# First version of the fused attention, post-norm and gated-FFN layer kernel, with five hand-synchronised engine streams and split float32r matmuls

A Trainium2 kernel in raw Bass, reviewed for correctness before it was run.

## The reference

~~~python
import numpy as np
import jax
import jax.numpy as jnp
def _softmax(x, axis=-1):
    return jax.nn.softmax(x, axis=axis)
def _gelu(x):
    return jax.nn.gelu(x, approximate=True)
def _silu(x):
    return jax.nn.silu(x)
def _sigmoid(x):
    return jax.nn.sigmoid(x)
def _layernorm(x, axis=-1, eps=1e-05):
    m = jnp.mean(x, axis=axis, keepdims=True)
    v = jnp.var(x, axis=axis, keepdims=True)
    return (x - m) / jnp.sqrt(v + eps)
def _scatter_add(tgt, idx, src, axis=0):
    return tgt.at[idx].add(src)
def _segment_sum(src, seg, n):
    return jax.ops.segment_sum(src, seg, n)
kernel_name = 'mk_seq_postln_d1_jaxref_r8_c81600'
def setup_inputs(seed: int=0):
    np.random.seed(seed)
    _w = jnp.asarray
    def _L0_attn_setup():
        import jax, jax.numpy as jnp
        import numpy as np
        B, N = (2, 256)
        H, R = (8, 64)
        IN_DIM, OUT_DIM = (64, 64)
        D = IN_DIM + OUT_DIM
        INIT = 1.0
        key = jax.random.key(seed)
        k1, k2, k3, k4 = jax.random.split(key, 4)
        x = jax.random.normal(k1, (B, N, D), dtype=jnp.float32)
        Wq = jax.random.normal(k2, (H * R, D), dtype=jnp.float32) * (INIT / np.sqrt(H * R * D))
        Wk = jax.random.normal(k3, (H * R, D), dtype=jnp.float32) * (INIT / np.sqrt(H * R * D))
        Wv = jax.random.normal(k4, (H * D, D), dtype=jnp.float32) * (INIT / np.sqrt(H * D * D))
        Wk = Wk.at[:, -1].set(0.0)
        rows = np.arange(1, H + 1) * D - 1
        Wv = Wv.at[rows, :IN_DIM].set(0.0)
        return {'x': x, 'Wq': Wq, 'Wk': Wk, 'Wv': Wv}
    _L0_attn_in = _L0_attn_setup()
    def _L0_ffn_setup():
        import jax, jax.numpy as jnp
        import numpy as np
        D_IN, D_HID = (128, 512)
        def _ternary(key, shape):
            return jax.random.randint(key, shape, -1, 2).astype(jnp.float32)
        def _tlin(x, w, s):
            return jnp.einsum('bsi,oi->bso', x, w) * s
        key = jax.random.key(seed)
        ks = jax.random.split(key, 12)
        inv = lambda fan: 1.0 / np.sqrt(fan).astype(np.float32)
        return {'x': jax.random.normal(ks[0], (4, 256, D_IN), dtype=jnp.float32), 'w1_w': _ternary(ks[1], (D_HID, D_IN)), 'w1_s': jax.random.uniform(ks[2], (D_HID,), dtype=jnp.float32) * inv(D_IN), 'w2_w': _ternary(ks[3], (D_HID, D_IN)), 'w2_s': jax.random.uniform(ks[4], (D_HID,), dtype=jnp.float32) * inv(D_IN), 'h1_w': _ternary(ks[5], (D_HID, D_HID)), 'h1_s': jax.random.uniform(ks[6], (D_HID,), dtype=jnp.float32) * inv(D_HID), 'h2_w': _ternary(ks[7], (D_HID, D_HID)), 'h2_s': jax.random.uniform(ks[8], (D_HID,), dtype=jnp.float32) * inv(D_HID), 'w3_w': _ternary(ks[9], (D_IN, D_HID)), 'w3_s': jax.random.uniform(ks[10], (D_IN,), dtype=jnp.float32) * inv(D_HID)}
    _L0_ffn_in = _L0_ffn_setup()
    _d = {'L0_attn_x': _L0_attn_in['x'], 'L0_attn_Wq': _L0_attn_in['Wq'], 'L0_attn_Wk': _L0_attn_in['Wk'], 'L0_attn_Wv': _L0_attn_in['Wv'], 'L0_ffn_w1_w': _L0_ffn_in['w1_w'], 'L0_ffn_w1_s': _L0_ffn_in['w1_s'], 'L0_ffn_w2_w': _L0_ffn_in['w2_w'], 'L0_ffn_w2_s': _L0_ffn_in['w2_s'], 'L0_ffn_h1_w': _L0_ffn_in['h1_w'], 'L0_ffn_h1_s': _L0_ffn_in['h1_s'], 'L0_ffn_h2_w': _L0_ffn_in['h2_w'], 'L0_ffn_h2_s': _L0_ffn_in['h2_s'], 'L0_ffn_w3_w': _L0_ffn_in['w3_w'], 'L0_ffn_w3_s': _L0_ffn_in['w3_s']}
    _x0 = _d['L0_attn_x']
    _d['L0_attn_x'] = jax.random.normal(jax.random.fold_in(jax.random.key(seed), 1), (32, 256, 128), dtype=_x0.dtype)
    del _x0
    return _d
def reference(L0_attn_x, L0_attn_Wq, L0_attn_Wk, L0_attn_Wv, L0_ffn_w1_w, L0_ffn_w1_s, L0_ffn_w2_w, L0_ffn_w2_s, L0_ffn_h1_w, L0_ffn_h1_s, L0_ffn_h2_w, L0_ffn_h2_s, L0_ffn_w3_w, L0_ffn_w3_s):
    def _L0_attn_ref(x, Wq, Wk, Wv):
        import jax, jax.numpy as jnp
        import numpy as np
        B, N = (2, 256)
        H, R = (8, 64)
        IN_DIM, OUT_DIM = (64, 64)
        D = IN_DIM + OUT_DIM
        INIT = 1.0
        b, n, d = x.shape
        Q = (x @ Wq.T).reshape(b, n, H, R)
        K = (x @ Wk.T).reshape(b, n, H, R)
        V = (x @ Wv.T).reshape(b, n, H, d)
        attn = jnp.einsum('bnhr,bmhr->bhnm', Q, K)
        attn = jax.nn.softmax(attn, axis=-1)
        out = jnp.einsum('bhnm,bmhd->bnd', attn, V)
        return out
    def _L0_ffn_ref(x, w1_w, w1_s, w2_w, w2_s, h1_w, h1_s, h2_w, h2_s, w3_w, w3_s):
        import jax, jax.numpy as jnp
        import numpy as np
        D_IN, D_HID = (128, 512)
        def _ternary(key, shape):
            return jax.random.randint(key, shape, -1, 2).astype(jnp.float32)
        def _tlin(x, w, s):
            return jnp.einsum('bsi,oi->bso', x, w) * s
        h = jax.nn.silu(_tlin(x, w1_w, w1_s)) * _tlin(x, w2_w, w2_s)
        h = jax.nn.gelu(_tlin(h, h1_w, h1_s), approximate=False)
        h = jax.nn.gelu(_tlin(h, h2_w, h2_s), approximate=False)
        return _tlin(h, w3_w, w3_s)
    x = L0_attn_x
    x = _layernorm(x + _L0_attn_ref(x, L0_attn_Wq, L0_attn_Wk, L0_attn_Wv), axis=-1)
    x = _layernorm(x + _L0_ffn_ref(x, L0_ffn_w1_w, L0_ffn_w1_s, L0_ffn_w2_w, L0_ffn_w2_s, L0_ffn_h1_w, L0_ffn_h1_s, L0_ffn_h2_w, L0_ffn_h2_s, L0_ffn_w3_w, L0_ffn_w3_s), axis=-1)
    return x
_drawn_inputs = setup_inputs
def setup_inputs(seed=0):
    import zlib
    import numpy as np
    out = dict(_drawn_inputs(seed))
    spreads = {}
    factors = {'L0_attn_Wq': 8.0,
     'L0_attn_Wk': 8.0,
     'L0_attn_Wv': 8.0,
     'L0_ffn_w1_w': 8.0,
     'L0_ffn_w1_s': 8.0,
     'L0_ffn_w2_w': 8.0,
     'L0_ffn_w2_s': 8.0,
     'L0_ffn_h1_w': 8.0,
     'L0_ffn_h1_s': 8.0,
     'L0_ffn_h2_w': 8.0,
     'L0_ffn_h2_s': 8.0,
     'L0_ffn_w3_w': 8.0,
     'L0_ffn_w3_s': 8.0}
    for name, (base, spread) in spreads.items():
        noise = np.random.default_rng([zlib.crc32(name.encode()), seed]).standard_normal(out[name].shape)
        drawn = base * np.exp(spread * noise) if base else spread * noise
        out[name] = jnp.asarray(drawn.astype(out[name].dtype))
    for name, factor in factors.items():
        out[name] = (out[name] * factor).astype(out[name].dtype)
    return out
~~~

## The kernel

A first version; none has passed the check yet.

The kernel computes the whole layer for 32 sequences, two at a time. It folds Wq and Wk into one matrix per head and runs the FFN of pair i-1 in slots of pair i's attention loop. Each fp32 matmul operand, outside the fold of Wq and Wk, is split into float32r hi and lo parts and multiplied in two or three passes. A run-time flag drops the weight-lo pass when the FFN weights are exact in float32r. All ordering is by counting semaphores, with the eight PSUM banks assigned by fixed tables.

~~~python
from contextlib import ExitStack
import concourse.bass as bass
from concourse import mybir
F32 = mybir.dt.float32
F32R = mybir.dt.float32r
I32 = mybir.dt.int32
ACT = mybir.ActivationFunctionType
ALU = mybir.AluOpType
AX = mybir.AxisListType
P = 128
D = 128
HID = 512
KC = HID // P
EPS = 1e-5
LEAD = 2
RING = 3
L1_SLOT, L2_SLOT, L3_SLOT, L4_SLOT = 2, 6, 10, 13
AT0_SLOT = 12
def layer_kernel(nc, x, wq, wk, wv, w1_w, w1_s, w2_w, w2_s, h1_w, h1_s, h2_w, h2_s, w3_w, w3_s, out):
    B, N, _ = x.shape
    H = wv.shape[0] // D
    R = wq.shape[0] // H
    PAIRS = B // 2
    TOK = 2 * N
    TT = TOK // P
    NT = N // P
    J = 2 * H
    VT = TT * H * D // TOK
    x_rows = x.rearrange("(i b) (t p) d -> i p (b t) d", b=2, p=P)
    out_rows = out.rearrange("(i b) (t p) d -> i p (b t) d", b=2, p=P)
    with ExitStack() as ctx:
        def sb(name, shape, dt=F32, at=None):
            return (at or ctx).enter_context(nc.sbuf_tensor(name, shape, dt))
        def sem(name):
            return ctx.enter_context(nc.semaphore(name))
        ident = sb("ident", [P, P])
        minus_half = sb("minus_half", [P, TT])
        NSC = 4 * KC + 2
        scales = sb("scales", [P, NSC])
        lo_max = sb("lo_max", [P, 8])
        lo_flag = sb("lo_flag", [P, 4])
        a_hi, a_lo = (sb(f"a_{s}", [P, H, D], F32R) for s in ("hi", "lo"))
        wv_hi, wv_lo = (sb(f"wv_{s}", [P, H * D], F32R) for s in ("hi", "lo"))
        w1_hi, w1_lo = (sb(f"w1_{s}", [P, HID], F32R) for s in ("hi", "lo"))
        w2_hi, w2_lo = (sb(f"w2_{s}", [P, HID], F32R) for s in ("hi", "lo"))
        h1_hi, h1_lo = (sb(f"h1_{s}", [P, KC, HID], F32R) for s in ("hi", "lo"))
        h2_hi, h2_lo = (sb(f"h2_{s}", [P, KC, HID], F32R) for s in ("hi", "lo"))
        w3_hi, w3_lo = (sb(f"w3_{s}", [P, KC, D], F32R) for s in ("hi", "lo"))
        with ExitStack() as early:
            wq_in = sb("wq_in", [R, H, D], at=early)
            wk_in = sb("wk_in", [R, H, D], at=early)
            wv_in = sb("wv_in", [P, H, D], at=early)
            w1_in = sb("w1_in", [P, KC, D], at=early)
            w2_in = sb("w2_in", [P, KC, D], at=early)
            h1_in = sb("h1_in", [P, KC, HID], at=early)
            h2_in = sb("h2_in", [P, KC, HID], at=early)
            w3_in = sb("w3_in", [P, HID], at=early)
            scales_in = sb("scales_in", [NSC, P], at=early)
        t_hi, t_lo = (sb(f"t_{s}", [P, H, TOK], F32R) for s in ("hi", "lo"))
        v_hi, v_lo = (sb(f"v_{s}", [P, TT, H * D], F32R) for s in ("hi", "lo"))
        prob = sb("prob", [P, RING, NT, N])
        pt_hi, pt_lo = (sb(f"pt_{s}", [P, RING, NT, N], F32R) for s in ("hi", "lo"))
        neg_max = sb("neg_max", [P, RING, NT])
        total = sb("total", [P, RING, NT])
        inv_total = sb("inv_total", [P, RING, NT])
        x_in = sb("x_in", [P, TT, D])
        res = sb("res", [P, TT, D])
        xt_hi, xt_lo = (sb(f"xt_{s}", [P, TOK], F32R) for s in ("hi", "lo"))
        at = sb("at", [P, N])
        x1 = sb("x1", [P, TT, D])
        x1t_hi, x1t_lo = (sb(f"x1t_{s}", [P, TOK], F32R) for s in ("hi", "lo"))
        silu_out = sb("silu_out", [P, 2, TOK])
        act32 = sb("act32", [P, RING, TOK])
        odd_hi, odd_lo = (sb(f"odd_{s}", [P, KC, TOK], F32R) for s in ("hi", "lo"))
        even_hi, even_lo = (sb(f"even_{s}", [P, KC, TOK], F32R) for s in ("hi", "lo"))
        yt = sb("yt", [P, TOK])
        y = sb("y", [P, TT, D])
        stats1, stats2 = (sb(f"stats{n}", [P, TT, 6]) for n in (1, 2))
        mv1, mv2 = (sb(f"mv{n}", [P, TT, 2]) for n in (1, 2))
        var_eps1, var_eps2 = (sb(f"var_eps{n}", [P, TT]) for n in (1, 2))
        rstd1, rstd2 = (sb(f"rstd{n}", [P, TT]) for n in (1, 2))
        bank = [ctx.enter_context(nc.psum_tensor(f"bank{n}", [P, 512], F32)) for n in range(8)]
        gp = bank[0:3]
        sc = bank[3:5]
        pt = bank[5:7]
        acc = bank[7]
        T_BANK = [gp[0], gp[1], sc[0], sc[1], gp[2], pt[0], gp[0], gp[1]]
        V_BANK = [pt[1], pt[0], gp[0], gp[1]] * 2
        AT_BANK = [gp[2], gp[2]]
        L1_BANK = [gp[n % 3] for n in range(2 * KC)]
        L2_BANK = [gp[2], gp[0], gp[1], gp[2]]
        L3_BANK = [gp[0], gp[1], gp[2], gp[0]]
        L4_BANK, YT_BANK, XT_BANK, X1T_BANK = gp[1], gp[0], gp[1], gp[2]
        (s_wqk, s_wv, s_wf, s_ident, s_prep_mm, s_prep_hi, s_prep_lo, s_lomax, s_flagt, s_flag,
         s_zero, s_scales_mm, s_scales, s_held) = (sem(n) for n in (
            "wqk_in", "wv_in", "wf_in", "ident_made", "prep_mm", "prep_hi", "prep_lo", "lomax_made",
            "flag_turned", "flag_made", "zeroed", "scales_mm", "scales_ready", "held"))
        s_xin, s_res, s_yfree = sem("x_in_landed"), sem("res_landed"), sem("y_free")
        s_xt_mm, s_xt_hi, s_xt_lo = sem("xt_mm"), sem("xt_hi"), sem("xt_lo")
        s_t_mm, s_t_hi, s_t_lo = sem("t_mm"), sem("t_hi"), sem("t_lo")
        s_v_mm, s_v_hi, s_v_lo = sem("v_mm"), sem("v_hi"), sem("v_lo")
        s_sc, s_max, s_exp, s_inv, s_norm = (sem(n) for n in ("scores", "max", "exp", "inv", "norm"))
        s_pt_mm, s_pt_hi, s_pt_lo, s_pv = (sem(n) for n in ("pt_mm", "pt_hi", "pt_lo", "pv"))
        s_acc, s_at, s_radd = sem("acc_copied"), sem("at_mm"), sem("res_added")
        s_ve1, s_rs1, s_x1 = sem("var_eps1"), sem("rstd1"), sem("x1_ready")
        s_st1, s_mv1, s_st2, s_mv2 = sem("stats1"), sem("mv1"), sem("stats2"), sem("mv2")
        s_x1t_mm, s_x1t_hi, s_x1t_lo = sem("x1t_mm"), sem("x1t_hi"), sem("x1t_lo")
        s_z1, s_z2, s_silu, s_gate = sem("z1"), sem("z2"), sem("silu"), sem("gate")
        s_l2, s_g2, s_l3, s_g3 = sem("l2_mm"), sem("gelu2"), sem("l3_mm"), sem("gelu3")
        s_1hi, s_1lo, s_2hi, s_2lo, s_3hi, s_3lo = (
            sem(f"l{n}_{s}") for n in (1, 2, 3) for s in ("hi", "lo"))
        s_l4, s_yt, s_yt_mm, s_yadd = sem("l4_mm"), sem("yt_ready"), sem("yt_mm"), sem("y_added")
        s_ve2, s_rs2, s_y = sem("var_eps2"), sem("rstd2"), sem("y_ready")
        block = ctx.enter_context(nc.Block())
        def steps(eng, step):
            step(0, None, False)
            with eng.Fori(1, PAIRS - 1) as i:
                step(i, i - 1, False)
            step(PAIRS - 1, PAIRS - 2, True)
            step(None, PAIRS - 1, True)
        G_FFN = 4
        PREP = [(a_hi[:, 0:4, :], a_lo[:, 0:4, :]), (a_hi[:, 4:8, :], a_lo[:, 4:8, :]),
                (wv_hi[:, 0:512], wv_lo[:, 0:512]), (wv_hi[:, 512:1024], wv_lo[:, 512:1024]),
                (w1_hi[:, :], w1_lo[:, :]), (w2_hi[:, :], w2_lo[:, :])]
        PREP += [(h1_hi[:, c, :], h1_lo[:, c, :]) for c in range(KC)]
        PREP += [(h2_hi[:, c, :], h2_lo[:, c, :]) for c in range(KC)]
        PREP += [(w3_hi[:, :, :], w3_lo[:, :, :])]
        NPREP = len(PREP)
        def hold(eng, s, value):
            eng.wait_ge(s, value)
            eng.sem_inc(s_held)
        def prep_bank(g, like):
            b = bank[g % 8][:, :]
            return b.rearrange("p (c n) -> p c n", n=D) if len(like.shape) == 3 else b
        @block.sync
        def _(sp):
            sp.dma_start(x_in[:, :, :], x_rows[0]).then_inc(s_xin, 16)
            sp.dma_start(wq_in[:, :, :], wq.rearrange("(h r) d -> r h d", h=H)).then_inc(s_wqk, 16)
            sp.dma_start(wk_in[:, :, :], wk.rearrange("(h r) d -> r h d", h=H)).then_inc(s_wqk, 16)
            sp.dma_start(wv_in[:, :, :], wv.rearrange("(h p) d -> p h d", h=H)).then_inc(s_wv, 16)
            sp.dma_start(w1_in[:, :, :], w1_w.rearrange("(c p) d -> p c d", p=P)).then_inc(s_wf, 16)
            sp.dma_start(w2_in[:, :, :], w2_w.rearrange("(c p) d -> p c d", p=P)).then_inc(s_wf, 16)
            sp.dma_start(h1_in[:, :, :], h1_w.rearrange("(c p) d -> p c d", p=P)).then_inc(s_wf, 16)
            sp.dma_start(h2_in[:, :, :], h2_w.rearrange("(c p) d -> p c d", p=P)).then_inc(s_wf, 16)
            sp.dma_start(w3_in[:, :], w3_w).then_inc(s_wf, 16)
            for n, s in enumerate((w1_s, w2_s, h1_s, h2_s)):
                sp.dma_start(scales_in[n * KC:(n + 1) * KC, :], s.rearrange("(c p) -> c p", p=P)).then_inc(s_wf, 16)
            for n in (4 * KC, 4 * KC + 1):
                sp.dma_start(scales_in[n:n + 1, :], w3_s.rearrange("(a p) -> a p", a=1)).then_inc(s_wf, 16)
            sp.dma_start(res[:, :, :], x_rows[0]).then_inc(s_res, 16)
            def step(i, f, last):
                if i is not None and not last:
                    sp.wait_ge(s_xt_mm, i + 1)
                    sp.dma_start(x_in[:, :, :], x_rows[i + 1]).then_inc(s_xin, 16)
                if f is not None:
                    if i is not None:
                        sp.wait_ge(s_x1, 2 * f + 2)
                        sp.dma_start(res[:, :, :], x_rows[i]).then_inc(s_res, 16)
                    sp.wait_ge(s_y, f + 1)
                    sp.dma_start(out_rows[f], y[:, :, :]).then_inc(s_yfree, 16)
            steps(sp, step)
            sp.wait_ge(s_yfree, 16 * (PAIRS + 1))
        @block.gpsimd
        def _(pool):
            nc.gpsimd.memset(ident[:, :], 0.0).then_inc(s_zero, 1)
            nc.gpsimd.memset(minus_half[:, :], -0.5).then_inc(s_zero, 1)
            nc.gpsimd.memset(y[:, :, :], 0.0).then_inc(s_yfree, 16)
            pool.wait_ge(s_zero, 1)
            nc.gpsimd.affine_select(out=ident[:, :], in_=ident[:, :], compare_op=ALU.not_equal, fill=1.0,
                                    base=0, pattern=[[-1, P]], channel_multiplier=1).then_inc(s_ident, 1)
            def norm(i, j):
                hold(pool, s_inv, i * J + j + 1)
                for nt in range(NT):
                    last = nc.gpsimd.tensor_scalar(prob[:, j % RING, nt, :], prob[:, j % RING, nt, :],
                                                   inv_total[:, j % RING, nt:nt + 1], None, ALU.mult)
                last.then_inc(s_norm, 1)
            def split(f, c, hi, lo, s_in, s_hi, s_lo):
                hold(pool, s_in, f * KC + c + 1)
                nc.gpsimd.tensor_copy(hi[:, c, :], act32[:, c % RING, :]).then_inc(s_hi, 1)
                if lo is not None:
                    pool.wait_ge(s_hi, f * KC + c + 1)
                    nc.gpsimd.tensor_tensor(lo[:, c, :], act32[:, c % RING, :], hi[:, c, :].bitcast(F32),
                                            ALU.subtract).then_inc(s_lo, 1)
            def layer_norm(count, first, n, src, dst, mv, var_eps, rstd, s_mv, s_ve, s_rs, s_out):
                tiles = slice(first, first + n)
                hold(pool, s_mv, (count + 1) * n)
                nc.gpsimd.tensor_scalar(var_eps[:, tiles], mv[:, tiles, 1], EPS, None,
                                        ALU.add).then_inc(s_ve, 1)
                pool.wait_ge(s_ve, count + 1)
                nc.gpsimd.tensor_tensor(rstd[:, tiles], var_eps[:, tiles], minus_half[:, tiles],
                                        ALU.pow).then_inc(s_rs, 1)
                hold(pool, s_rs, count + 1)
                for t in range(first, first + n):
                    last = nc.gpsimd.tensor_scalar(dst[:, t, :], src[:, t, :], mv[:, t, 0:1],
                                                   rstd[:, t:t + 1], ALU.subtract, ALU.mult)
                last.then_inc(s_out, 1)
            def norm1(f, b):
                layer_norm(2 * f + b, NT * b, NT, res, x1, mv1, var_eps1, rstd1, s_mv1, s_ve1, s_rs1, s_x1)
            def step(i, f, last):
                if f is not None:
                    norm1(f, 1)
                if i is not None:
                    for j in range(LEAD):
                        norm(i, j)
                for j in range(J):
                    if i is not None and j + LEAD < J:
                        norm(i, j + LEAD)
                    if f is not None:
                        if j == L1_SLOT:
                            for c in range(KC):
                                split(f, c, odd_hi, None, s_gate, s_1hi, None)
                        if j == L2_SLOT:
                            for c in range(KC):
                                split(f, c, even_hi, even_lo, s_g2, s_2hi, s_2lo)
                        if j == L3_SLOT:
                            for c in range(KC):
                                split(f, c, odd_hi, odd_lo, s_g3, s_3hi, s_3lo)
                if f is not None:
                    pool.wait_ge(s_yfree, 16 * (f + 1))
                    layer_norm(f, 0, TT, x1, y, mv2, var_eps2, rstd2, s_mv2, s_ve2, s_rs2, s_y)
                if i is not None:
                    norm1(i, 0)
            steps(pool, step)
        @block.scalar
        def _(act):
            def copy(dst, src):
                return nc.scalar.activation(dst, src, ACT.Copy)
            for g, (hi, _lo) in enumerate(PREP):
                act.wait_ge(s_prep_mm, g + 1)
                copy(hi, prep_bank(g, hi)).then_inc(s_prep_hi, 1)
            act.wait_ge(s_scales_mm, 1)
            copy(scales[:, :], acc[:, 0:NSC]).then_inc(s_scales, 1)
            act.wait_ge(s_scales, 1)
            def xt_part(i):
                act.wait_ge(s_xt_mm, i + 1)
                copy(xt_hi[:, :], XT_BANK[:, :]).then_inc(s_xt_hi, 1)
            def acc_copy(i, b):
                act.wait_ge(s_pv, i * J + (b + 1) * H)
                if b == 1:
                    act.wait_ge(s_at, 2 * i + 1)
                elif not isinstance(i, int) or i > 0:
                    act.wait_ge(s_at, 2 * i)
                copy(at[:, :], acc[:, b * N:(b + 1) * N]).then_inc(s_acc, 1)
            def exp(i, j):
                act.wait_ge(s_max, i * J + j + 1)
                if j >= RING:
                    act.wait_ge(s_pt_mm, i * J + j - RING + 1)
                for nt in range(NT):
                    last = nc.scalar.activation(prob[:, j % RING, nt, :], sc[j % 2][:, nt * N:(nt + 1) * N],
                                                ACT.Exp, bias=neg_max[:, j % RING, nt:nt + 1],
                                                accum_out=total[:, j % RING, nt:nt + 1])
                last.then_inc(s_exp, 1)
            def pt_part(i, j):
                act.wait_ge(s_pt_mm, i * J + j + 1)
                if j >= RING:
                    act.wait_ge(s_pv, i * J + j - RING + 1)
                copy(pt_hi[:, j % RING, :, :], pt[j % 2].rearrange("p (t n) -> p t n", n=N)).then_inc(s_pt_hi, 1)
            def v_part(i, v):
                act.wait_ge(s_v_mm, i * VT + v + 1)
                copy(v_hi[:, v // 2, (v % 2) * 512:(v % 2 + 1) * 512], V_BANK[v][:, :]).then_inc(s_v_hi, 1)
            def gelus(f, banks, n_scale, s_mm, s_out, s_lo):
                for c in range(KC):
                    act.wait_ge(s_mm, f * KC + c + 1)
                    if c >= RING:
                        act.wait_ge(s_lo, f * KC + c - RING + 1)
                    nc.scalar.activation(act32[:, c % RING, :], banks[c][:, :], ACT.Gelu,
                                         scale=scales[:, n_scale * KC + c:n_scale * KC + c + 1]).then_inc(s_out, 1)
            xt_part(0)
            def step(i, f, last):
                if f is not None:
                    acc_copy(f, 1)
                if i is not None:
                    for h in range(H):
                        act.wait_ge(s_t_mm, i * H + h + 1)
                        copy(t_hi[:, h, :], T_BANK[h][:, :]).then_inc(s_t_hi, 1)
                    for v in range(VT):
                        if v < LEAD:
                            exp(i, v)
                        v_part(i, v)
                for j in range(J):
                    if i is not None:
                        if j + LEAD < J:
                            exp(i, j + LEAD)
                        pt_part(i, j)
                    if j == 0 and f is not None:
                        act.wait_ge(s_x1t_mm, f + 1)
                        copy(x1t_hi[:, :], X1T_BANK[:, :]).then_inc(s_x1t_hi, 1)
                    if i is not None and j == H + 1:
                        acc_copy(i, 0)
                    if f is None:
                        continue
                    if j == L1_SLOT:
                        for c in range(KC):
                            act.wait_ge(s_z1, f * KC + c + 1)
                            if c >= 2:
                                act.wait_ge(s_gate, f * KC + c - 1)
                            nc.scalar.activation(silu_out[:, c % 2, :], L1_BANK[2 * c][:, :], ACT.Silu,
                                                 scale=scales[:, c:c + 1]).then_inc(s_silu, 1)
                    if j == L2_SLOT:
                        gelus(f, L2_BANK, 2, s_l2, s_g2, s_2lo)
                    if j == L3_SLOT:
                        gelus(f, L3_BANK, 3, s_l3, s_g3, s_3lo)
                    if j == L4_SLOT:
                        act.wait_ge(s_l4, f + 1)
                        nc.scalar.activation(yt[:, :], L4_BANK[:, :], ACT.Copy,
                                             scale=scales[:, 4 * KC:4 * KC + 1]).then_inc(s_yt, 1)
                if i is not None and not last:
                    xt_part(i + 1)
            steps(act, step)
        @block.vector
        def _(dve):
            def minus(dst, src, hi):
                return nc.vector.tensor_tensor(dst, src, hi.bitcast(F32), ALU.subtract)
            for g, (hi, lo) in enumerate(PREP):
                dve.wait_ge(s_prep_hi, g + 1)
                minus(lo, prep_bank(g, lo), hi).then_inc(s_prep_lo, 1)
            def xt_part(i):
                dve.wait_ge(s_xt_hi, i + 1)
                minus(xt_lo[:, :], XT_BANK[:, :], xt_hi[:, :]).then_inc(s_xt_lo, 1)
            def flag():
                dve.wait_ge(s_prep_lo, NPREP)
                for n, lo in enumerate((w1_lo[:, :], w2_lo[:, :], h1_lo[:, :, :], h2_lo[:, :, :], w3_lo[:, :, :])):
                    nc.vector.tensor_reduce(lo_max[:, n:n + 1], lo.bitcast(F32), AX.X if n < 2 else AX.XY,
                                            ALU.max, apply_absolute_value=True).then_inc(s_lomax, 1)
                dve.wait_ge(s_lomax, 5)
                nc.vector.tensor_reduce(lo_max[:, 5:6], lo_max[:, 0:5], AX.X, ALU.max).then_inc(s_lomax, 1)
                dve.wait_ge(s_flagt, 1)
                nc.vector.tensor_reduce(lo_flag[0:1, 0:1], acc[0:1, 0:P], AX.X, ALU.max).then_inc(s_flag, 1)
            def res_add(i, b):
                dve.wait_ge(s_at, 2 * i + b + 1)
                if b == 0:
                    dve.wait_ge(s_res, 16 * (i + 1))
                half = res[:, NT * b:NT * (b + 1), :]
                nc.vector.tensor_tensor(half, AT_BANK[b][:, 0:N].rearrange("p (t d) -> p t d", d=D), half,
                                        ALU.add).then_inc(s_radd, 1)
                dve.wait_ge(s_radd, 2 * i + b + 1)
                for t in range(NT * b, NT * (b + 1)):
                    nc.vector.bn_stats(stats1[:, t, :], res[:, t, :]).then_inc(s_st1, 1)
                for t in range(NT * b, NT * (b + 1)):
                    hold(dve, s_st1, i * TT + t + 1)
                    nc.vector.bn_aggr(mv1[:, t, :], stats1[:, t, :]).then_inc(s_mv1, 1)
            def row_max(i, j):
                dve.wait_ge(s_sc, i * J + j + 1)
                nc.vector.tensor_reduce(neg_max[:, j % RING, :], sc[j % 2].rearrange("p (t m) -> p t m", m=N),
                                        AX.X, ALU.max, negate=True).then_inc(s_max, 1)
            def inverse(i, j):
                dve.wait_ge(s_exp, i * J + j + 1)
                nc.vector.reciprocal(inv_total[:, j % RING, :], total[:, j % RING, :]).then_inc(s_inv, 1)
            def l1_lo(f, c):
                dve.wait_ge(s_1hi, f * KC + c + 1)
                minus(odd_lo[:, c, :], act32[:, c % RING, :], odd_hi[:, c, :]).then_inc(s_1lo, 1)
            xt_part(0)
            flag()
            def step(i, f, last):
                if i is not None:
                    for h in range(H):
                        dve.wait_ge(s_t_hi, i * H + h + 1)
                        minus(t_lo[:, h, :], T_BANK[h][:, :], t_hi[:, h, :]).then_inc(s_t_lo, 1)
                    for j in range(LEAD):
                        row_max(i, j)
                if f is not None:
                    res_add(f, 1)
                if i is not None:
                    for v in range(VT):
                        if v < LEAD:
                            inverse(i, v)
                        dve.wait_ge(s_v_hi, i * VT + v + 1)
                        cols = slice((v % 2) * 512, (v % 2 + 1) * 512)
                        minus(v_lo[:, v // 2, cols], V_BANK[v][:, :], v_hi[:, v // 2, cols]).then_inc(s_v_lo, 1)
                for j in range(J):
                    if i is not None:
                        if j + LEAD < J:
                            row_max(i, j + LEAD)
                            inverse(i, j + LEAD)
                        dve.wait_ge(s_pt_hi, i * J + j + 1)
                        minus(pt_lo[:, j % RING, :, :], pt[j % 2].rearrange("p (t n) -> p t n", n=N),
                              pt_hi[:, j % RING, :, :]).then_inc(s_pt_lo, 1)
                    if j == 0 and f is not None:
                        dve.wait_ge(s_x1t_hi, f + 1)
                        minus(x1t_lo[:, :], X1T_BANK[:, :], x1t_hi[:, :]).then_inc(s_x1t_lo, 1)
                    if j == AT0_SLOT and i is not None:
                        res_add(i, 0)
                    if j == L1_SLOT and f is not None:
                        for c in range(KC):
                            dve.wait_ge(s_silu, f * KC + c + 1)
                            dve.wait_ge(s_z2, f * KC + c + 1)
                            if c >= RING:
                                dve.wait_ge(s_1lo, f * KC + c - RING + 1)
                            nc.vector.scalar_tensor_tensor(
                                out=act32[:, c % RING, :], in0=L1_BANK[2 * c + 1][:, :], scalar=scales[:, KC + c:KC + c + 1],
                                in1=silu_out[:, c % 2, :], op0=ALU.mult, op1=ALU.mult).then_inc(s_gate, 1)
                            if c >= 1:
                                l1_lo(f, c - 1)
                        l1_lo(f, KC - 1)
                if f is not None:
                    dve.wait_ge(s_yt_mm, f + 1)
                    nc.vector.tensor_tensor(x1[:, :, :], YT_BANK.rearrange("p (t d) -> p t d", d=D), x1[:, :, :],
                                            ALU.add).then_inc(s_yadd, 1)
                if i is not None and not last:
                    xt_part(i + 1)
                if f is not None:
                    dve.wait_ge(s_yadd, f + 1)
                    for t in range(TT):
                        nc.vector.bn_stats(stats2[:, t, :], x1[:, t, :]).then_inc(s_st2, 1)
                    for t in range(TT):
                        hold(dve, s_st2, f * TT + t + 1)
                        nc.vector.bn_aggr(mv2[:, t, :], stats2[:, t, :]).then_inc(s_mv2, 1)
            steps(dve, step)
        @block.tensor
        def _(pe):
            mm, turn = nc.tensor.matmul, nc.tensor.transpose
            def three(dst, w_hi, w_lo, m_hi, m_lo, start, stop):
                mm(dst, w_hi, m_hi, start=start, stop=False)
                mm(dst, w_hi, m_lo, start=False, stop=False)
                return mm(dst, w_lo, m_hi, start=False, stop=stop)
            def turns(dst, blocks, s_out):
                for n, b in enumerate(blocks):
                    last = turn(dst[:, n * P:(n + 1) * P], b, ident[:, :])
                last.then_inc(s_out, 1)
            def turn_x(i):
                pe.wait_ge(s_xin, 16 * (i + 1))
                turns(XT_BANK, [x_in[:, t, :] for t in range(TT)], s_xt_mm)
            pe.wait_ge(s_wqk, 32)
            for g in range(2):
                for h in range(4):
                    last = mm(bank[g][:, h * D:(h + 1) * D], wq_in[:, 4 * g + h, :], wk_in[:, 4 * g + h, :],
                              start=True, stop=True)
                last.then_inc(s_prep_mm, 1)
            pe.wait_ge(s_ident, 1)
            pe.wait_ge(s_wv, 16)
            for g in range(2):
                turns(bank[2 + g], [wv_in[:, 4 * g + h, :] for h in range(4)], s_prep_mm)
            pe.wait_ge(s_wf, 16 * 11)
            blocks = [[w1_in[:, c, :] for c in range(KC)], [w2_in[:, c, :] for c in range(KC)]]
            for w in (h1_in, h2_in):
                blocks += [[w[:, o, c * P:(c + 1) * P] for o in range(KC)] for c in range(KC)]
            blocks += [[w3_in[:, c * P:(c + 1) * P] for c in range(KC)]]
            for n, b in enumerate(blocks):
                g = G_FFN + n
                if g >= 8:
                    pe.wait_ge(s_prep_lo, g - 7)
                turns(bank[g % 8], b, s_prep_mm)
            pe.wait_ge(s_prep_lo, NPREP)
            turn_x(0)
            turn(acc[:, 0:NSC], scales_in[:, :], ident[0:NSC, 0:NSC]).then_inc(s_scales_mm, 1)
            pe.wait_ge(s_scales, 1)
            pe.wait_ge(s_lomax, 6)
            turn(acc[0:1, 0:P], lo_max[:, 5:6], ident[:, :]).then_inc(s_flagt, 1)
            pe.wait_ge(s_flag, 1)
            any_lo = pe.value_load(lo_flag[0:1, 0:1].bitcast(I32))
            def layer(o, dst, w_hi, w_lo, m_hi, m_lo, s_parts, f, with_lo):
                n = len(w_hi)
                for c in range(n):
                    if s_parts is not None and o == 0:
                        pe.wait_ge(s_parts, f * KC + c + 1)
                    mm(dst, w_hi[c], m_hi[c], start=(c == 0), stop=False)
                    last = mm(dst, w_hi[c], m_lo[c], start=False, stop=(c == n - 1 and not with_lo))
                    if with_lo:
                        last = mm(dst, w_lo[c], m_hi[c], start=False, stop=(c == n - 1))
                return last
            def either(emit):
                with pe.If(any_lo):
                    emit(True)
                with pe.Else():
                    emit(False)
            def layer1(i, f, with_lo):
                for o in range(KC):
                    cols = slice(o * P, (o + 1) * P)
                    for which, (hi, lo, s_out) in enumerate(((w1_hi, w1_lo, s_z1), (w2_hi, w2_lo, s_z2))):
                        n = 2 * o + which
                        if n == 0:
                            pe.wait_ge(s_x1t_lo, f + 1)
                        if n in (0, 1) and i is not None:
                            pe.wait_ge(s_v_lo, i * VT + VT - 1 + n)
                        if n >= 3:
                            m = (n - 3) // 2
                            pe.wait_ge(s_gate if (n - 3) % 2 else s_silu, f * KC + m + 1)
                        layer(o, L1_BANK[n][:, :], [hi[:, cols]], [lo[:, cols]], [x1t_hi[:, :]],
                              [x1t_lo[:, :]], None, f, with_lo).then_inc(s_out, 1)
            def layer23(f, banks, w_hi, w_lo, m_hi, m_lo, s_prior, n_prior, s_parts, s_free, s_out, with_lo):
                pe.wait_ge(s_prior, f * KC + n_prior)
                for o in range(KC):
                    cols = slice(o * P, (o + 1) * P)
                    if o == KC - 1:
                        pe.wait_ge(s_free, f * KC + 1)
                    layer(o, banks[o][:, :], [w_hi[:, c, cols] for c in range(KC)],
                          [w_lo[:, c, cols] for c in range(KC)], [m_hi[:, c, :] for c in range(KC)],
                          [m_lo[:, c, :] for c in range(KC)], s_parts, f, with_lo).then_inc(s_out, 1)
            def layer4(f, with_lo):
                pe.wait_ge(s_g3, f * KC + 2)
                layer(0, L4_BANK[:, :], [w3_hi[:, c, :] for c in range(KC)], [w3_lo[:, c, :] for c in range(KC)],
                      [odd_hi[:, c, :] for c in range(KC)], [odd_lo[:, c, :] for c in range(KC)],
                      s_3lo, f, with_lo).then_inc(s_l4, 1)
            def project_t(i):
                pe.wait_ge(s_xt_lo, i + 1)
                for h in range(H):
                    if h >= 6:
                        pe.wait_ge(s_t_lo, i * H + h - 5)
                    three(T_BANK[h][:, :], a_hi[:, h, :], a_lo[:, h, :], xt_hi[:, :], xt_lo[:, :],
                          True, True).then_inc(s_t_mm, 1)
            def project_v(i):
                for v in range(VT):
                    if 1 <= v < 4:
                        pe.wait_ge(s_t_lo, i * H + 5 + v)
                    if v >= 4:
                        pe.wait_ge(s_v_lo, i * VT + v - 3)
                    rows = slice((v // 2) * P, (v // 2 + 1) * P)
                    cols = slice((v % 2) * 512, (v % 2 + 1) * 512)
                    three(V_BANK[v][:, :], xt_hi[:, rows], xt_lo[:, rows], wv_hi[:, cols], wv_lo[:, cols],
                          True, True).then_inc(s_v_mm, 1)
            def scores(i, j):
                b, h = j // H, j % H
                if j < H:
                    pe.wait_ge(s_t_lo, i * H + max(h + 1, j + 3 if j < 2 else 0))
                if j >= 2:
                    pe.wait_ge(s_exp, i * J + j - 1)
                for nt in range(NT):
                    q = slice(b * N + nt * P, b * N + (nt + 1) * P)
                    m = slice(b * N, (b + 1) * N)
                    last = three(sc[j % 2][:, nt * N:(nt + 1) * N], t_hi[:, h, q], t_lo[:, h, q],
                                 xt_hi[:, m], xt_lo[:, m], True, True)
                last.then_inc(s_sc, 1)
            def turn_prob(i, j):
                pe.wait_ge(s_norm, i * J + j + 1)
                if j < 2:
                    pe.wait_ge(s_v_lo, i * VT + 6 - j)
                else:
                    pe.wait_ge(s_pt_lo, i * J + j - 1)
                turns(pt[j % 2], [prob[:, j % RING, nt, mt * P:(mt + 1) * P]
                                  for mt in range(NT) for nt in range(NT)], s_pt_mm)
            def times_v(i, j):
                b, h = j // H, j % H
                pe.wait_ge(s_pt_lo, i * J + j + 1)
                if j == 0:
                    pe.wait_ge(s_v_lo, (i + 1) * VT)
                if j == H:
                    pe.wait_ge(s_acc, 2 * i + 1)
                for mt in range(NT):
                    v = slice(h * D, (h + 1) * D)
                    last = three(acc[:, b * N:(b + 1) * N], v_hi[:, b * NT + mt, v], v_lo[:, b * NT + mt, v],
                                 pt_hi[:, j % RING, mt, :], pt_lo[:, j % RING, mt, :],
                                 h == 0 and mt == 0, h == H - 1 and mt == NT - 1)
                last.then_inc(s_pv, 1)
            def turn_attention(i, b):
                pe.wait_ge(s_acc, 2 * i + b + 1)
                turns(AT_BANK[b], [at[:, t * P:(t + 1) * P] for t in range(NT)], s_at)
            def step(i, f, last):
                if i is not None:
                    project_t(i)
                if f is not None:
                    if i is not None:
                        pe.wait_ge(s_t_lo, i * H + 5)
                    turn_attention(f, 1)
                if i is not None:
                    for j in range(LEAD):
                        scores(i, j)
                    project_v(i)
                for j in range(J):
                    if i is not None:
                        if j + LEAD < J:
                            scores(i, j + LEAD)
                        turn_prob(i, j)
                        if j >= 2:
                            times_v(i, j - 2)
                    if f is not None:
                        if j == 0:
                            pe.wait_ge(s_x1, 2 * f + 2)
                            turns(X1T_BANK, [x1[:, t, :] for t in range(TT)], s_x1t_mm)
                        if j == L1_SLOT:
                            either(lambda w: layer1(i, f, w))
                        if j == L2_SLOT:
                            either(lambda w: layer23(f, L2_BANK, h1_hi, h1_lo, odd_hi, odd_lo, s_gate, 3, s_1lo, s_g2, s_l2, w))
                        if j == L3_SLOT:
                            either(lambda w: layer23(f, L3_BANK, h2_hi, h2_lo, even_hi, even_lo, s_g2, 2, s_2lo, s_g3, s_l3, w))
                        if j == L4_SLOT:
                            either(lambda w: layer4(f, w))
                    if j == AT0_SLOT and i is not None:
                        if f is not None:
                            pe.wait_ge(s_g3, f * KC + 3)
                        turn_attention(i, 0)
                if i is not None:
                    times_v(i, J - 2)
                if f is not None:
                    pe.wait_ge(s_yt, f + 1)
                    turns(YT_BANK, [yt[:, t * P:(t + 1) * P] for t in range(TT)], s_yt_mm)
                if i is not None:
                    if not last:
                        turn_x(i + 1)
                    times_v(i, J - 1)
            steps(pe, step)
_INS = ["L0_attn_x", "L0_attn_Wq", "L0_attn_Wk", "L0_attn_Wv", "L0_ffn_w1_w", "L0_ffn_w1_s", "L0_ffn_w2_w",
        "L0_ffn_w2_s", "L0_ffn_h1_w", "L0_ffn_h1_s", "L0_ffn_h2_w", "L0_ffn_h2_s", "L0_ffn_w3_w", "L0_ffn_w3_s"]
def kernel(**inputs):
    import numpy as np
    import concourse.bacc as bacc
    from concourse.bass_utils import run_bass_kernel_spmd
    nc = bacc.Bacc("TRN2", target_bir_lowering=False, num_devices=1)
    arrays, args = {}, []
    for name in _INS:
        a = np.ascontiguousarray(inputs[name])
        arrays[f"in_{name}"] = a
        args.append(nc.dram_tensor(f"in_{name}", a.shape, mybir.dt.from_np(a.dtype), kind="ExternalInput").ap())
    shape = arrays["in_L0_attn_x"].shape
    args.append(nc.dram_tensor("out_x", shape, F32, kind="ExternalOutput").ap())
    layer_kernel(nc, *args)
    r = run_bass_kernel_spmd(nc, [arrays], core_ids=[0])
    return r.results[0]["out_x"]
~~~

## The check

The check is the build for the chip, then a run in the instruction-level simulator with its race detector on. The run must end, and the outputs must be finite and agree with the reference within bounds. The ways it can end:

A. it passes
B. a data race: two accesses to the same memory (SBUF, PSUM or DRAM) that nothing orders, a PSUM bank conflict among them
C. a semaphore race: a wait that different increments can meet, or an increment or clear that is not ordered with a wait and can change what the wait sees
D. deadlock or hang: instructions wait on each other for ever, whether the build finds the cycle, the simulator stops, or the run times out
E. NaN or inf turns up in an output or on the way
F. wrong values: finite, but they differ from the reference by more than the check allows
G. a read of memory that was never written or still holds another tile's data, or an access out of bounds
H. the build refuses the kernel: no space, an operand or instruction that the hardware rules do not allow, or a check of the builder such as low-precision accumulation
I. the chip stops the program with an error

## The review, before the run

**SBUF space.** The constants take about 62 KB and the loop tensors about 147 KB, roughly 209,060 bytes per partition. The SBUF page leaves about 208 KiB (212,992), so it fits by under 4 KB. It fits only because the `early` tensors are reused by `t_*` and `v_hi`. ACT first writes `t_hi` after `s_t_mm`, which follows every PE read of `early`. Safe.

**Preparation.** `PREP` has 15 entries, and PE signals 2+2+11 = 15 times. Reuse of `bank[g % 8]` waits on `s_prep_lo >= g-7`, which is exactly the release of g-8. `s_wf` gets 11 DMAs and the wait is 176. The scale and flag transposes share `acc`, ordered by `s_scales` and `s_flag`.

**gp banks.**
- T6 and T7 reuse b0 and b1 after `s_t_lo` 1 and 2.
- V1..V3 wait for `s_t_lo` 6, 7, 8, matching T5 in b5, T6 in b0 and T7 in b1.
- L1 n=0 and n=1 wait for V6 and V7. For n=3..7 the waits are silu1, gate1, silu2, gate2, silu3, each the last reader of that bank.
- L2's first bank b2 held n=5 and waits for gate 3. L2's last b2 waits for gelu 1. L3 and L4 follow the same pattern.
- `AT_BANK[0]` (b2) waits for `s_g3` 3, the reader of `L3_BANK[2]`.
- The last step skips the `s_t_lo` wait before `turn_attention(f, 1)`. `times_v(15, 14)` already waited for `pt_lo(14)`, which DVE issues after `res_add(15, 0)`. Safe.

**Score, pt and acc banks.** `scores(j)` waits for `exp(j-2)`. `turn_prob(j)` waits for `pt_lo(j-2)`, or for V5/V4 when j is 0/1. The second batch's `start=True` clears the written bits of all of `acc`, but j == H waits for `s_acc >= 2i+1`. The next pair's first `times_v` follows `turn_attention(f, 1)`, which waited for `2f+2`.

**Rings of three.** `prob` is released by `s_pt_mm` and `pt_hi` by `s_pv`. `neg_max`, `total` and `inv_total` are released through the exp, inv and norm chain. `act32` passes gate → L2 → L3 → next gate through `s_1lo`, `s_2lo`, `s_3lo` and `s_yt_mm`. All close at j < 3 through PE program order.

**Deadlock.** At each j the order is scores(j+2), row_max, exp, inverse, norm, and none of these waits on anything later. `acc_copy(i, 0)` sits at ACT j=9, PE's `times_v(7)` is at j=9, and the dependent `times_v(8)` is at j=10. FFN slots block PE only on work that ACT, DVE and Pool reach in the same slot or earlier. No cycle found.

**DMA buffers.** `x_in` reloads after `s_xt_mm`, `res` after `s_x1 >= 2f+2`, and `y` is rewritten after `s_yfree >= 16(f+1)`. The final 16·17 equals the memset's 16 plus 16 stores.

**Same-engine reads.** `s_radd`, `s_st1`, `s_yadd`, `s_ve`, `s_rs`, `s_2hi` and `s_3hi` are all waited on. `minus_half` has no direct wait (`wait_ge(s_zero, 1)` covers only `ident`). It is ordered through the later `affine_select`, `s_ident`, PE and DVE, given in-order Pool completion. `s_held` takes increments from two engines but nothing waits on it.

**Layouts and numerics.** A, T, V, P^T and the FFN transposes index correctly. Ternary weights times 8 should be exact in float32r, so `any_lo` reads integer 0 and the short branch runs. FFN magnitudes grow to about 1e7, harmless in fp32, and the final norm removes the scale. Every float32r operand is written by an instruction with a float32r output. Pool touches no PSUM, and DVE takes one PSUM input at most.

**Least trusted.** The builder-facing forms deserve the least trust: `pe.If(any_lo)` on a loaded value, a compute `then_inc(s_yfree, 16)`, Pool `tensor_tensor` with `pow`, and use of `early` tensors after their scope closes. The Trainium skill's overview says compute semaphores step by 1, so the 16 is unusual, though its count is consistent. No line shown rules these out, and none shows a refusal.

A 0.60, B 0.08, C 0.04, D 0.05, E 0.02, F 0.05, G 0.03, H 0.12, I 0.01

Forecast: A

## The result

The version passed the check.

## Why

The check passed, so the build accepted the kernel, the run ended, the race detector stayed quiet and the outputs agreed. No earlier try and no run with a part removed is shown. What follows is read from the code, and every broken variant named is not run.

**`gp[0]` across pairs.** `YT_BANK` and `T_BANK[0]` are both `gp[0]`. PE writes the next pair's T0 with no wait on `s_yadd`. `project_t` waits on `pe.wait_ge(s_xt_lo, i + 1)`, and DVE issues that `xt_part(i + 1)` after the addition that reads `YT_BANK`. DVE order therefore carries the release. Moving `xt_part(i + 1)` above the addition would let T0 overwrite `gp[0]` while it is still unread.

**Score banks after T.** T2 and T3 sit in `sc[0]` and `sc[1]`. `max(h + 1, j + 3 if j < 2 else 0)` asks for `s_t_lo` 3 and 4 within the pair. With `h + 1` alone, pair 0 would have waited for no more than 2, the value T7 needs. Score 0 could then overwrite T2 before it was read. Pairs 1 to 15 also have `pe.wait_ge(s_t_lo, i * H + 5)` ahead of the scores, so only pair 0 depends on this term.

**FFN banks.** V6 and V7 leave `gp[0]` and `gp[1]`, and L1's n = 0 and 1 wait for `i * VT + 7` and `+ 8`. n = 2 takes `gp[2]`, which held the transposed x1. The `s_x1t_lo` wait at n = 0 covers it, because DVE is that bank's last reader. n = 3 to 7 wait for silu 1, gate 1, silu 2, gate 2 and silu 3.

**`acc`.** Its two halves are accumulation groups in one bank. The Trainium skill's PSUM page says a first matmul clears the written bits of the whole bank over the quadrants it writes. Group 1 opens at j = 8, after `pe.wait_ge(s_acc, 2 * i + 1)`, when group 0 is complete and copied. The next pair's group 0 follows `turn_attention(f, 1)`, which waited for `2f + 2`. Without the j == H wait, PE could write the bank while ACT reads it.

**Rings of three.** Within a pair, exp j reuses a `prob` slot after transpose j−3, and `pt_hi` j reuses its slot after product j−3. Score j waits for exp j−2, which also frees `neg_max` j−3.

**`act32`.** Its hand-over between layers works because the next layer's first output group waits for all four lo parts.

**Counts.** There are 15 prep groups and 11 `s_wf` loads, for 176. `s_yfree` gets 16 from the memset and 16 from each of 16 stores, which is 272, the final wait. `s_mv1` gains four per pair, and `(count + 1) * n` asks for `4f + 2(b + 1)`.

**Space.** The tensors that live together take about 208,900 bytes per partition, against about 208 KiB usable by the SBUF page. The early inputs, about 34.5 KiB, would not fit on top. Only PE reads them, and all those reads precede the first `s_t_mm`.

**Numbers.** Row maxima are subtracted before the exponential. Operands of the float32r matmuls are split into hi and lo. The FFN's weight-lo product runs whenever the flag is non-zero, so either branch is meant to give the right result.

**Not settled.** Which branch ran is not shown. Nor is the error margin, nor what `s_held` achieves: nothing waits on it. The pass shows that `pe.If`, the increment of 16 from a memset and Pool's `pow` were accepted and computed well enough.

## On a chip

No chip run is shown. The Trainium skill's ScalarE page describes activations as table fits with stated error budgets, so the margin of Exp, Silu and Gelu on silicon stays open. Several orderings, such as T0 over `YT_BANK` and the use of `minus_half`, rest on in-order completion within one engine, as the code shows; their behaviour on a chip is not run.

## The review in hindsight

The forecast was right. What supported it was matching bank reuses to their last readers with a number, for example `turn_attention(f, 1)` in the last step, where the `s_t_lo` wait is absent and `pt_lo(14)` and DVE order close the reuse.

At least two gaps remain. The list of `gp` banks starts at T6 and never closes T0 over `YT_BANK`, although that release has no wait of its own and rests on DVE program order. L1's n = 2 is also left out.

The statement that ternary weights "should be exact in float32r, so `any_lo` reads integer 0" is supported by the printed reference, where each of these weights is -8, 0 or 8, but the run does not show which branch ran. It did not matter, because both branches increment the same semaphores and both are meant to be correct.

The review's doubts about builder-facing forms were reasonable, and the pass resolved them for the build and the simulator. It gave H 0.12 without a line that showed a refusal.

## What to carry to other kernels

In a hand-synchronised kernel with fixed bank tables, list for every bank write the last reader on each engine and the wait that covers it, including reuse across trips. Where no direct wait exists, check that a later datapath instruction of the same reader engine signals the writer on its completion, directly or through other engines (a semaphore step on a sequencer-only instruction does not show that earlier reads have finished, unless it is on or behind an explicit drain, or behind a wait that covers them), and treat that program order as part of the design. Work out the first and last trips separately, since waits that cover the middle trips may be absent there. Where two accumulation groups share a PSUM bank and its partitions, check that one is complete before the other's first matmul, and that no other engine is still reading the bank when that matmul writes it.
